# A change to a kernel

A Trainium2 kernel in raw Bass. Each change is traced through the code before it is run; then its result is given, and at the end why.

## The inputs

The reference program's inputs, by name, type and shape:

~~~text
x: float32 [4, 512, 512]
fside_BxS2xS2_0: float32 [4, 512, 512]
ctx_1024: float32 [4, 512, 256]
g_xattn: float32 [1]
g_ffn: float32 [1]
L0_ffn_gate_kernel: float32 [512, 8]
L0_ffn_wi_0: float32 [8, 512, 512]
L0_ffn_wi_1: float32 [8, 512, 512]
L0_ffn_wo: float32 [8, 512, 512]
~~~

## The kernel

This version passes the check below. Parts that the changes do not touch are left out, as marked.

~~~python
import concourse.bass as bass
from concourse import mybir
from concourse.alu_op_type import AluOpType as ALU
from contextlib import ExitStack
F32, BF16, F16 = mybir.dt.float32, mybir.dt.bfloat16, mybir.dt.float16
I32, U32 = mybir.dt.int32, mybir.dt.uint32
ACT = mybir.ActivationFunctionType
AX = mybir.AxisListType
P = 128
B, T, D = 4, 512, 512
I = 256
E, M, TOPK = 8, 512, 2
TJ = T // P
DC, IC, MC = D // P, I // P, M // P
NT = B * TJ
SLOT_TILES = B * T * TOPK // P + E - 1
IDX_COLS = SLOT_TILES + 3
ROW = D + E
EPS_Q, QMAX, EPS_LN = 1e-6, 127.0, 1e-5
MAGIC = 1.5 * 2.0 ** 23
KC = 3 * DC
KW = KC * M
LAST_LOWS = 6
RING = 4
SPLIT_SCALE = 2.0 ** 8
H_TOP = 2.0 ** 12
def program(nc, x, guw, dw, g_xattn, g_ffn, gate_kernel, wi_0, wi_1, wo, out):
    rows = nc.dram_tensor("token_rows", [B * T, ROW], F32, kind="Internal").ap()
# ... lines 29 to 36 left out
    with ctx:
        def sb(name, shape, dt):
            return ctx.enter_context(nc.sbuf_tensor(name, shape, dt))
        def pb(name):
            return ctx.enter_context(nc.psum_tensor(name, [P, 512], F32))
        experts = sb("experts", [P, E, KC, 2, M], F16)
        flat = experts[:].rearrange("p e k h n -> p (e k h n)").bitcast(F32)
        LATE = 3
        cursor = [(E - LATE) * KW]
        def early(words):
            at = cursor[0]
            cursor[0] += words
            assert cursor[0] <= E * KW
            return flat[:, at:at + words]
        X1 = early(TJ * D).rearrange("p (j d) -> p j d", d=D)
        W1 = early(TJ * D).rearrange("p (r d) -> p r d", d=D)
# ... lines 53 to 55 left out
        FREED = (cursor[0] - (E - LATE) * KW) // M
        XR = early(TJ * D).rearrange("p (j d) -> p j d", d=D)
        t2_words = early(8 * I)
        T2 = t2_words.rearrange("p (k i) -> p k i", i=I)
        XN2 = t2_words.rearrange("p (j d) -> p j d", d=D)
        A = early(TJ * I).rearrange("p (j i) -> p j i", i=I)
        W2 = early(TJ * I).rearrange("p (r i) -> p r i", i=I)
# ... lines 63 to 66 left out
        REGION = 3328
        region = sb("region", [P, REGION], F32)
        def part(at, words):
            assert at + words <= REGION
            return region[:, at:at + words]
        s1_row = part(0, D)
# ... lines 73 to 75 left out
        OT = part(1792, 2 * D).rearrange("p (s d) -> p s d", s=2)
# ... lines 77 to 80 left out
        RT = 8 * P + NT * IDX_COLS
# ... lines 82 to 86 left out
        G = part(0, 2 * ROW).rearrange("p (s c) -> p s c", s=2)
        YS = part(2 * ROW, D)
# ... lines 89 to 91 left out
        XT = ring[:, 0, :].bitcast(F16).rearrange("p (h c s) -> p h c s", h=2, c=DC)
        HT = ring[:, 1, :].bitcast(F16).rearrange("p (h c s) -> p h c s", h=2, c=MC)
        SIL, HH = ring[:, 2, :], ring[:, 3, :]
# ... lines 95 to 134 left out
        TV = [pb(f"TV{k}") for k in range(2)]
        TA = [pb(f"TA{k}") for k in range(2)]
        RB = [pb(f"RB{k}") for k in range(2)]
        AC = [pb(f"AC{k}") for k in range(2)]
        counts = dict(
            x1_in=(1, 0), w1_in=(1, 0), w2_in=(0, 1), xr_in=(0, 1), x_out_done=(0, 1), rows_done=(0, 1),
            var1_ready=(1, 0), sd1_ready=(1, 0), norm1_ready=(1, 0), xn1_ready=(TJ, 0),
            var2_ready=(0, 1), sd2_ready=(0, 1), norm2_ready=(0, 1), xn2_ready=(0, TJ),
            tv_full=(2 * DC, 2 * IC), tv_free=(2 * DC, 2 * IC),
            ta_full=(2 * DC, 2 * IC + TJ), ta_free=(2 * DC, 2 * IC + TJ), ac_full=(TJ, TJ), ac_free=(TJ, TJ),
            ratio1_ready=(1, 0), root1_ready=(1, 0), smooth1_ready=(1, 0),
            ratio2_ready=(0, 1), root2_ready=(0, 1), smooth2_ready=(0, 1),
            s1_row_full=(1, 0), s1_row_ready=(1, 0), inv1_full=(1, 0), rows2_full=(0, 1), s2_row_ready=(0, 1),
            w1_scaled=(TJ, 0), w2_scaled=(0, TJ), qx_ready=(1, 0), qw1_ready=(1, 0), qa_ready=(0, 1), qw2_ready=(0, 1),
            magic1_ready=(8, 0), magic2_ready=(0, 8), scale1_full=(1, 0), scale1_ready=(1, 0),
            scale2_full=(0, 1), scale2_ready=(0, 1), silu_ready=(TJ, 0), a_ready=(TJ, 0),
            x2_ready=(0, TJ), logits_full=(0, 1), logits_sb=(0, 1), logits_t_full=(0, 1),
            high_ready=(KC, 0), low_ready=(KC, 0),
        )
        names = """ident_zero consts_ready gates_in gate_in experts_split tanh_ready w_out_done v_chain v_passed pe_passed
            exp_ready diff_ready cw_row_ready mask_ready counts_full onehot_ready
            onehot_u_ready spare_full onehot_used slots_ready p_chain p_passed
            weight_taken xT_full xT_high xT_low h0_full h1_full sil_ready hh_ready
            h_scaled hT_full hT_high hT_low y_full ys_ready ys_free cw_ready scattered""".split()
        S = {n: ctx.enter_context(nc.semaphore(n)) for n in list(counts) + names}
        gathered = [ctx.enter_context(nc.semaphore(f"gathered{s}")) for s in range(2)]
        chunk_in = [ctx.enter_context(nc.semaphore(f"chunk_in{k}")) for k in range(RING)]
        block = ctx.enter_context(nc.Block())
        DMA_UNIT = {n: 16 for n in ("x1_in", "w1_in", "w2_in", "xr_in", "x_out_done", "rows_done")}
        class Values:
            def __init__(self):
                self.step, self.past = None, 0
            def enter(self, step, past):
                self.step, self.past = step, past
            def at(self, name, n):
                first, second = counts[name]
                unit = DMA_UNIT.get(name, 1)
                if self.past == 0:
                    return unit * n
                if self.past == B:
                    return unit * (first + (B - 1) * (first + second) + n)
                return self.step * (unit * (first + second)) + unit * (first + n)
        def steps(engine, body, values):
            values.enter(None, 0)
            body(0, None)
            with engine.Fori(0, B - 1) as b:
                values.enter(b, 1)
                body(b + 1, b)
            values.enter(None, B)
            body(None, B - 1)
        def cols(ap, n):
            return ap.unsqueeze(2).to_broadcast([P, ap.shape[1], n])
        expert_chunk = [[expert_v[k // DC][:, :, k % DC, :]] for k in range(KC)]
        @block.sync
        def _(sp):
            def chunk(e, k):
                sp.dma_start(ring[:, k % RING, :],
                             expert_v[k // DC][bass.ds(e, 1), :, k % DC, :].rearrange("a p n -> (a p) n")
                             ).then_inc(chunk_in[k % RING], 16)
            for k in range(RING):
                chunk(0, k)
            for k in range(RING, KC):
                sp.wait_ge(S["low_ready"], k - RING + 1)
                chunk(0, k)
            with sp.Fori(1, E) as e:
                for k in range(KC):
                    sp.wait_ge(S["low_ready"], e * KC + k - RING + 1)
                    chunk(e, k)
# ... lines 203 to 208 left out
        def low_part(engine, e, k, compute=nc.gpsimd):
            engine.wait_ge(S["high_ready"], e * KC + k + 1)
            at = experts[:, bass.ds(e, 1), k, :, :].rearrange("p a h n -> p (a h) n")
            compute.tensor_tensor(at[:, 1, :], ring[:, k % RING, :], at[:, 0, :],
                                  ALU.subtract).then_inc(S["low_ready"], 1)
        def split_turns(emit, engine, e, chunks, done=0):
            done, chunks = [done], done + chunks
            def some(n):
                for _ in range(min(n, chunks - done[0])):
                    emit(engine, e + done[0] // KC, done[0] % KC)
                    done[0] += 1
            return some
        def split_share(first, second):
            if second is None:
                return 0, 2 * KC
            return (B + 1, FREED) if first is None else (first + 1, KC)
        @block.vector
        def _(dve):
            V = nc.vector
            values = Values()
            chain = [0, 0]
            CHAIN = (12, 16)
            counts["v_chain"] = CHAIN
            def link(ins):
                chain[0] += 1
                ins.then_inc(S["v_chain"], 1)
                dve.wait_ge(S["v_chain"], values.at("v_chain", chain[0]))
            def gap():
                dve.sem_inc(S["v_passed"], 1)
            dve.sem_inc(S["tv_free"], 2)
            dve.sem_inc(S["ac_free"], 2)
            def body(first, second):
                chain[0] = 0
                at = values.at
                two = second is not None
                one = first is not None
                ac = [0]
                def statistics(h, tile_of, ready):
                    gap()
                    for j in range(TJ):
                        last = V.bn_stats(bst[:, h, j, :], tile_of(j))
                    link(last)
                    gap()
                    for j in range(TJ):
                        last = V.bn_aggr(mv[:, h, j, :], bst[:, h, j, :])
                    link(last)
                    V.tensor_scalar(var_eps[:, h, :], mv[:, h, :, 1], EPS_LN, None, ALU.add).then_inc(S[ready], 1)
                def normaliser(h, sd_ready, ready):
                    dve.wait_ge(S[sd_ready], at(sd_ready, 1))
                    link(V.reciprocal(rstd[:, h, :], sd[:, h, :]))
                    V.scalar_tensor_tensor(shift[:, h, :], mv[:, h, :, 0], -1.0, rstd[:, h, :],
                                           ALU.mult, ALU.mult).then_inc(S[ready], 1)
                def column_maxima(h, which, n):
                    for c in range(n):
                        dve.wait_ge(S["tv_full"], at("tv_full", tv[0] + 1))
                        V.tensor_reduce(amax[:, h, which, c:c + 1], TV[tv[0] % 2][:], axis=AX.X,
                                        op=ALU.max, apply_absolute_value=True).then_inc(S["tv_free"], 1)
                        tv[0] += 1
                def smoothing_ratio(h, n, ready):
                    dve.wait_ge(S["tv_free"], 2 + at("tv_free", tv[0]))
                    link(V.tensor_scalar(amax_c[:, h, :, 0:n], amax[:, h, :, 0:n], EPS_Q, None, ALU.max))
                    link(V.reciprocal(amax_r[:, h, 0:n], amax_c[:, h, 0, 0:n]))
                    V.tensor_tensor(ratio[:, h, 0:n], amax_c[:, h, 1, 0:n], amax_r[:, h, 0:n],
                                    ALU.mult).then_inc(S[ready], 1)
                def smoothing(h, n, root_ready, ready):
                    dve.wait_ge(S[root_ready], at(root_ready, 1))
                    link(V.tensor_scalar(smooth[:, h, 0, 0:n], smooth[:, h, 0, 0:n], EPS_Q, None, ALU.max))
                    V.reciprocal(smooth[:, h, 1, 0:n], smooth[:, h, 0, 0:n]).then_inc(S[ready], 1)
                def row_scales(h, which, tiles, ready):
                    link(V.tensor_reduce(rowmax[:, h, which, :], tiles, axis=AX.X, op=ALU.max,
                                         apply_absolute_value=True))
                    link(V.tensor_scalar(qscale[:, h, which, :], rowmax[:, h, which, :], EPS_Q, 1.0 / QMAX,
                                         ALU.max, ALU.mult))
                    V.reciprocal(qinv[:, h, which, :], qscale[:, h, which, :]).then_inc(S[ready], 1)
                tv = [0]
                if one:
                    dve.wait_ge(S["x1_in"], at("x1_in", 1))
                    statistics(0, lambda j: X1[:, j, :], "var1_ready")
                if two:
                    column_maxima(1, 1, IC)
                    column_maxima(1, 0, IC)
                    smoothing_ratio(1, IC, "ratio2_ready")
                if one:
                    normaliser(0, "sd1_ready", "norm1_ready")
                    column_maxima(0, 0, DC)
                if two:
                    smoothing(1, IC, "root2_ready", "smooth2_ready")
                    dve.wait_ge(S["s2_row_ready"], at("s2_row_ready", 1))
                    for j in range(TJ):
                        last = V.tensor_tensor(T2[:, 4 + j, :], A[:, j, :], RB[1][:, I:2 * I], ALU.mult)
                    link(last)
                    row_scales(1, 1, T2[:, 4:8, :], "qa_ready")
                if one:
                    column_maxima(0, 1, DC)
                    smoothing_ratio(0, DC, "ratio1_ready")
                if two:
                    dve.wait_ge(S["w2_scaled"], at("w2_scaled", TJ))
                    row_scales(1, 0, T2[:, 0:4, :], "qw2_ready")
                if one:
                    smoothing(0, DC, "root1_ready", "smooth1_ready")
                    dve.wait_ge(S["inv1_full"], at("inv1_full", 1))
                    for j in range(TJ):
                        last = V.tensor_tensor(T1[:, 4 + j, :], X1[:, j, :], RB[0][:], ALU.mult)
                    link(last)
                    row_scales(0, 1, T1[:, 4:8, :], "qx_ready")
                if two:
                    dve.wait_ge(S["scale2_ready"], at("scale2_ready", 1))
                    for j in range(TJ):
                        dve.wait_ge(S["ac_full"], at("ac_full", ac[0] + 1))
                        if j >= 2:
                            dve.wait_ge(S["x2_ready"], at("x2_ready", j - 1))
                        V.scalar_tensor_tensor(OT[:, j % 2, :], AC[j % 2][:], qscale[:, 1, 1, j:j + 1],
                                               w2_scale_row, ALU.mult, ALU.mult).then_inc(S["ac_free"], 1)
                        ac[0] += 1
                if one:
                    dve.wait_ge(S["w1_scaled"], at("w1_scaled", TJ))
                    row_scales(0, 0, T1[:, 0:4, :], "qw1_ready")
                if two:
                    dve.wait_ge(S["x2_ready"], at("x2_ready", TJ))
                    statistics(1, lambda j: XR[:, j, :], "var2_ready")
                if one:
                    dve.wait_ge(S["scale1_ready"], at("scale1_ready", 1))
                    for j in range(TJ):
                        dve.wait_ge(S["ac_full"], at("ac_full", ac[0] + 1))
                        V.scalar_tensor_tensor(T1[:, j, :], AC[j % 2][:], qscale[:, 0, 1, j:j + 1],
                                               w1_scale_row, ALU.mult, ALU.mult).then_inc(S["ac_free"], 1)
                        ac[0] += 1
                if two:
                    normaliser(1, "sd2_ready", "norm2_ready")
                    dve.wait_ge(S["logits_t_full"], at("logits_t_full", 1))
                    link(V.tensor_copy(logits[:].rearrange("p j e -> p (j e)"), AC[1][:, 0:TJ * E]))
                    gap()
                    for j in range(TJ):
# ... lines 342 to 346 left out
                    link(last)
                    V.tensor_copy(top[:, bass.ds(second * TJ, TJ), :], row_top[:])
                    link(V.tensor_copy(choice[:, bass.ds(second * TJ, TJ), :], row_top_i[:, :, 0:2]))
                want = (CHAIN[0] if one else 0) + (CHAIN[1] if two else 0)
                assert chain[0] <= want, chain[0]
                if chain[0] < want:
                    dve.sem_inc(S["v_chain"], want - chain[0])
            dve.wait_ge(S["consts_ready"], 1)
            steps(dve, body, values)
            dve.wait_ge(S["ac_free"], 2 + TJ * 2 * B)
            base = sum(CHAIN) * B
            chain[0] = 0
            def link(ins):
                chain[0] += 1
                ins.then_inc(S["v_chain"], 1)
                dve.wait_ge(S["v_chain"], base + chain[0])
            oh = [rt[k].rearrange("p e n -> p (e n)").rearrange("p (n e) -> p n e", e=E) for k in range(2)]
            diff, prob1, prob2, den = (tm[:, k, 0:NT] for k in (1, 2, 3, 4))
# ... lines 365 to 458 left out
            def take_weights(at, s, turn):
                dve.wait_ge(gathered[s], turn * 16)
                V.tensor_tensor(cwm, G[:, s, D:ROW], slot_onehot[:, bass.ds(at, 1), :].rearrange("p a e -> p (a e)"),
                                ALU.mult).then_inc(S["weight_taken"], 1)
# ... lines 463 to 480 left out
                V.tensor_scalar(hcap, hmax, 1e-30, 1.0 / H_TOP, ALU.max, ALU.mult).then_inc(S["v_chain"], 1)
# ... lines 482 to 485 left out
            def output(n):
                dve.wait_ge(S["y_full"], n)
                dve.wait_ge(S["ys_free"], n)
                V.tensor_scalar(YS, RB[0][:], cwy, None, ALU.mult).then_inc(S["ys_ready"], 1)
# ... lines 490 to 517 left out
        def _(act):
            C = nc.scalar
            values = Values()
            def load(dst, src, row, sem):
                act.dma_start(dst, src[bass.ds(row, 1)].rearrange("a p j d -> (a p) j d")).then_inc(S[sem], 16)
# ... lines 523 to 525 left out
            act.dma_start(gates[:, 1:2], g_ffn.unsqueeze(0).to_broadcast([P, 1])).then_inc(S["gates_in"], 16)
            act.dma_start(gate_sb[:], gate_kernel.rearrange("(c p) e -> p c e", p=P)).then_inc(S["gate_in"], 16)
            load(W2, dw_v, 0, "w2_in")
            load(XR, x_v, 0, "xr_in")
            act.sem_inc(S["ta_free"], 2)
            act.wait_ge(S["gates_in"], 32)
            C.activation(tanh_g[:], gates[:], ACT.Tanh).then_inc(S["tanh_ready"], 1)
            act.wait_ge(S["tanh_ready"], 1)
            def body(first, second):
                at = values.at
                one, two = first is not None, second is not None
                ta = [0]
                high = split_turns(high_part, act, *split_share(first, second))
                def evacuate(dst, bias):
                    act.wait_ge(S["ta_full"], at("ta_full", ta[0] + 1))
                    bank = TA[ta[0] % 2][:]
                    if len(dst.shape) == 3:
                        bank = bank.rearrange("p (c t) -> p c t", c=dst.shape[1])
                    C.activation(dst, bank, ACT.Copy, bias=bias).then_inc(S["ta_free"], 1)
                    ta[0] += 1
                def deviations(h, wait, ready):
                    act.wait_ge(S[wait], at(wait, 1))
                    C.activation(sd[:, h, :], var_eps[:, h, :], ACT.Sqrt).then_inc(S[ready], 1)
                def smooth_root(h, n, wait, ready):
                    act.wait_ge(S[wait], at(wait, 1))
                    C.activation(smooth[:, h, 0, 0:n], ratio[:, h, 0:n], ACT.Sqrt).then_inc(S[ready], 1)
                def normalise(h, wait, src, dst, ready):
                    act.wait_ge(S[wait], at(wait, 1))
                    for j in range(TJ):
                        C.activation(dst[:, j, :], src[:, j, :], ACT.Identity, bias=shift[:, h, j:j + 1],
                                     scale=rstd[:, h, j:j + 1]).then_inc(S[ready], 1)
                def round_rows(h, which, tiles, wait, ready):
                    act.wait_ge(S[wait], at(wait, 1))
                    for j in range(TJ):
                        C.activation(tiles[:, j, :], tiles[:, j, :], ACT.Copy, bias=MAGIC,
                                     scale=qinv[:, h, which, j:j + 1]).then_inc(S[ready], 1)
                if one:
                    deviations(0, "var1_ready", "sd1_ready")
                if two:
                    smooth_root(1, IC, "ratio2_ready", "root2_ready")
                high(2)
                if one:
                    normalise(0, "norm1_ready", X1, X1, "xn1_ready")
                if two:
                    act.wait_ge(S["rows2_full"], at("rows2_full", 1))
                    C.activation(s2_row, RB[1][:, 0:I], ACT.Copy).then_inc(S["s2_row_ready"], 1)
                    round_rows(1, 1, T2[:, 4:8, :], "qa_ready", "magic2_ready")
                    for c in range(IC):
                        evacuate(aqT[:, c, :], -MAGIC)
                high(3)
                if one:
                    smooth_root(0, DC, "ratio1_ready", "root1_ready")
                    act.wait_ge(S["s1_row_full"], at("s1_row_full", 1))
                    C.activation(s1_row, RB[0][:], ACT.Copy).then_inc(S["s1_row_ready"], 1)
                if two:
                    round_rows(1, 0, T2[:, 0:4, :], "qw2_ready", "magic2_ready")
                    load(W2, dw_v, (second + 1) % B, "w2_in")
                    for c in range(IC):
                        evacuate(w2qT[:, c, :], -MAGIC)
                    act.wait_ge(S["scale2_full"], at("scale2_full", 1))
                    C.activation(w2_scale_row, RB[1][:], ACT.Copy,
                                 scale=tanh_g[:, 0:1]).then_inc(S["scale2_ready"], 1)
                high(2)
                if one:
                    round_rows(0, 1, T1[:, 4:8, :], "qx_ready", "magic1_ready")
                    load(X1, x_v, (first + 1) % B, "x1_in")
                    for c in range(DC):
                        evacuate(xqT[:, c, :], -MAGIC)
                high(2)
                if one:
                    round_rows(0, 0, T1[:, 0:4, :], "qw1_ready", "magic1_ready")
                    load(W1, guw_v, (first + 1) % B, "w1_in")
                    for c in range(DC):
                        evacuate(w1qT[:, c, :], -MAGIC)
                    act.wait_ge(S["scale1_full"], at("scale1_full", 1))
                    C.activation(w1_scale_row, RB[0][:], ACT.Copy).then_inc(S["scale1_ready"], 1)
                if two:
                    deviations(1, "var2_ready", "sd2_ready")
                    act.dma_start(out_v[:, bass.ds(second * TJ, TJ), :], XR).then_inc(S["x_out_done"], 16)
                    normalise(1, "norm2_ready", XR, XN2, "xn2_ready")
                if one:
                    for j in range(TJ):
                        act.wait_ge(S["ac_free"], 2 + at("ac_free", (TJ if two else 0) + j + 1))
                        C.activation(T1[:, 4 + j, 0:I], T1[:, j, 0:I], ACT.Silu).then_inc(S["silu_ready"], 1)
                if two:
                    act.wait_ge(S["xn2_ready"], at("xn2_ready", TJ))
                    act.dma_start(rows_v[:, bass.ds(second * TJ, TJ), 0:D], XN2).then_inc(S["rows_done"], 16)
                    for j in range(TJ):
                        evacuate(xn2T[:, :, j * P:(j + 1) * P], 0.0)
                    act.wait_ge(S["logits_full"], at("logits_full", 1))
                    C.activation(logits_e[0:E, :], AC[0][0:E, :], ACT.Copy).then_inc(S["logits_sb"], 1)
                if not one:
                    act.wait_ge(S["x1_in"], 16 * (B + 1))
                    act.wait_ge(S["w1_in"], 16 * (B + 1))
                high(3 * KC)
                if two:
                    act.wait_ge(S["x_out_done"], at("x_out_done", 1))
                    load(XR, x_v, (second + 1) % B, "xr_in")
                    act.wait_ge(S["rows_done"], at("rows_done", 1))
            steps(act, body, values)
            act.wait_ge(S["diff_ready"], 1)
# ... lines 627 to 635 left out
            def x_high(at):
                act.wait_ge(S["xT_full"], at + 1)
                C.activation(XT[:, 0].rearrange("p c s -> p (c s)"), TV[0][:], ACT.Copy,
                             scale=SPLIT_SCALE).then_inc(S["xT_high"], 1)
            def silu(at):
                act.wait_ge(S["h0_full"], at + 1)
                C.activation(SIL, AC[0][:], ACT.Silu, scale=SPLIT_SCALE ** -2).then_inc(S["sil_ready"], 1)
            def h_high(at):
                act.wait_ge(S["hT_full"], at + 1)
                C.activation(HT[:, 0].rearrange("p c s -> p (c s)"), TV[1][:], ACT.Copy).then_inc(S["hT_high"], 1)
# ... lines 646 to 657 left out
        def _(pe):
            T_ = nc.tensor
            values = Values()
            pe.wait_ge(S["consts_ready"], 1)
            pe.wait_ge(S["gate_in"], 16)
            def body(first, second):
                at = values.at
                one, two = first is not None, second is not None
                tv, ta, ac = [0], [0], [0]
                def transposes(k, banks, full, free, tiles):
                    pe.wait_ge(S[free], 1 + at(free, k[0]))
                    for n, t in enumerate(tiles):
                        last = T_.transpose(banks[k[0] % 2][:, n * P:(n + 1) * P], t, ident[:])
                    last.then_inc(S[full], 1)
                    k[0] += 1
                def to_vector(tiles):
                    transposes(tv, TV, "tv_full", "tv_free", tiles)
                def to_scalar(tiles):
                    transposes(ta, TA, "ta_full", "ta_free", tiles)
                def chunks(tiles, n):
                    return [[tiles[:, j, c * P:(c + 1) * P] for j in range(TJ)] for c in range(n)]
                def spread(bank, at_col, col, n):
                    for c in range(n):
                        last = T_.matmul(bank[:, at_col + c * P:at_col + (c + 1) * P],
                                         col[:, c:c + 1].to_broadcast([P, P]), ident[:], start=True, stop=True)
                    return last
                def product(aT, wT, n):
                    for j in range(TJ):
                        pe.wait_ge(S["ac_free"], 1 + at("ac_free", ac[0]))
                        for c in range(n):
                            last = T_.matmul(AC[j % 2][:], aT[:, c, j * P:(j + 1) * P], wT[:, c, :],
                                             start=(c == 0), stop=(c == n - 1))
                        last.then_inc(S["ac_full"], 1)
                        ac[0] += 1
                if two:
                    pe.wait_ge(S["a_ready"], at("a_ready", 0))
                    for tiles in chunks(A, IC):
                        to_vector(tiles)
                    pe.wait_ge(S["w2_in"], at("w2_in", 1))
                    for tiles in chunks(W2, IC):
                        to_vector(tiles)
                if one:
                    pe.wait_ge(S["w1_in"], at("w1_in", 1))
                    for tiles in chunks(W1, DC):
                        to_vector(tiles)
                if two:
                    pe.wait_ge(S["smooth2_ready"], at("smooth2_ready", 1))
                    spread(RB[1], 0, smooth[:, 1, 0, :], IC)
                    spread(RB[1], I, smooth[:, 1, 1, :], IC).then_inc(S["rows2_full"], 1)
                if one:
                    pe.wait_ge(S["xn1_ready"], at("xn1_ready", TJ))
                    for tiles in chunks(X1, DC):
                        to_vector(tiles)
                if two:
                    pe.wait_ge(S["magic2_ready"], at("magic2_ready", TJ))
                    for tiles in chunks(T2[:, 4:8, :], IC):
                        to_scalar(tiles)
                if one:
                    pe.wait_ge(S["smooth1_ready"], at("smooth1_ready", 1))
                    spread(RB[0], 0, smooth[:, 0, 0, :], DC).then_inc(S["s1_row_full"], 1)
                    pe.wait_ge(S["s1_row_ready"], at("s1_row_ready", 1))
                    spread(RB[0], 0, smooth[:, 0, 1, :], DC).then_inc(S["inv1_full"], 1)
                if two:
                    pe.wait_ge(S["magic2_ready"], at("magic2_ready", 8))
                    for tiles in chunks(T2[:, 0:4, :], IC):
                        to_scalar(tiles)
                    spread(RB[1], 0, qscale[:, 1, 0, :], TJ).then_inc(S["scale2_full"], 1)
                    pe.wait_ge(S["ta_free"], 2 + at("ta_free", ta[0]))
                    product(aqT, w2qT, IC)
                if one:
                    pe.wait_ge(S["magic1_ready"], at("magic1_ready", TJ))
                    for tiles in chunks(T1[:, 4:8, :], DC):
                        to_scalar(tiles)
                    pe.wait_ge(S["magic1_ready"], at("magic1_ready", 8))
                    for tiles in chunks(T1[:, 0:4, :], DC):
                        to_scalar(tiles)
                    spread(RB[0], 0, qscale[:, 0, 0, :], TJ).then_inc(S["scale1_full"], 1)
                    pe.wait_ge(S["ta_free"], 2 + at("ta_free", ta[0]))
                    product(xqT, w1qT, DC)
                if two:
                    for j in range(TJ):
                        pe.wait_ge(S["xn2_ready"], at("xn2_ready", j + 1))
                        to_scalar([XN2[:, j, c * P:(c + 1) * P] for c in range(DC)])
                    pe.wait_ge(S["ta_free"], 2 + at("ta_free", ta[0]))
                    pe.wait_ge(S["ac_free"], 2 + at("ac_free", ac[0]))
                    for c in range(DC):
                        last = T_.matmul(AC[0][0:E, :], gate_sb[:, c, :], xn2T[:, c, :],
# ... lines 745 to 747 left out
                    pe.sem_inc(S["pe_passed"], 1)
# ... lines 749 to 774 left out
            def transpose_h():
                for c in range(MC):
                    last = T_.transpose(TV[1][:, c * P:(c + 1) * P], HH[:, c * P:(c + 1) * P], ident[:])
                last.then_inc(S["hT_full"], 1)
# ... lines 779 to 814 left out
        def _(pool):
            G_ = nc.gpsimd
# ... lines 817 to 826 left out
            G_.iota(token16[:], pattern=[[P, 2]], base=0, channel_multiplier=1, **imprecise)
            pool.wait_ge(S["ident_zero"], 2)
            G_.affine_select(out=upper[:], in_=upper[:], compare_op=ALU.is_gt, fill=0.0, base=0,
                             pattern=[[1, P]], channel_multiplier=-1)
            G_.affine_select(out=ident[:], in_=ident[:], compare_op=ALU.not_equal, fill=1.0, base=0,
                             pattern=[[-1, P]], channel_multiplier=1).then_inc(S["consts_ready"], 1)
            def body(first, second):
                at = values.at
                one, two = first is not None, second is not None
                low = split_turns(low_part, pool, *split_share(first, second))
                low(2)
                if two:
                    pool.wait_ge(S["s2_row_ready"], at("s2_row_ready", 1))
                    for j in range(TJ):
                        G_.tensor_tensor(T2[:, j, :], W2[:, j, :], s2_row, ALU.mult).then_inc(S["w2_scaled"], 1)
                low(3)
                if one:
                    pool.wait_ge(S["s1_row_ready"], at("s1_row_ready", 1))
                    for j in range(TJ):
                        G_.tensor_tensor(T1[:, j, :], W1[:, j, :], s1_row, ALU.mult).then_inc(S["w1_scaled"], 1)
                low(2)
                if two:
                    pool.wait_ge(S["xr_in"], at("xr_in", 1))
                    for j in range(TJ):
                        pool.wait_ge(S["ac_free"], 2 + at("ac_free", j + 1))
                        G_.tensor_tensor(XR[:, j, :], XR[:, j, :], OT[:, j % 2, :], ALU.add).then_inc(S["x2_ready"], 1)
                low(2)
                if one:
                    for j in range(TJ):
                        pool.wait_ge(S["silu_ready"], at("silu_ready", j + 1))
                        G_.tensor_tensor(A[:, j, :], T1[:, 4 + j, 0:I], T1[:, j, I:2 * I],
                                         ALU.mult).then_inc(S["a_ready"], 1)
                low(3 * KC)
            steps(pool, body, values)
            def take(dst, at, n):
                G_.tensor_copy(dst, slot_token[:, bass.ds(at, 1)]).then_inc(S["p_chain"], 1)
                pool.wait_ge(S["p_chain"], n)
                pool.sem_inc(S["p_passed"], 1)
            def gather(s):
                G_.indirect_dma_start(out=G[:, s, :], out_offset=None, in_=rows,
                                      in_offset=bass.IndirectOffsetOnAxis(ap=idx_gather[:, s:s + 1], axis=0),
                                      ).then_inc(gathered[s], 16)
            def scatter():
                G_.indirect_dma_start(out=out_rows, in_=YS, in_offset=None, compute_op=ALU.add,
                                      out_offset=bass.IndirectOffsetOnAxis(ap=idx_scatter[:, 0:1], axis=0),
                                      ).then_inc(S["scattered"], 16)
# ... lines 873 to 906 left out
_INS = ["x", "fside_BxS2xS2_0", "ctx_1024", "g_xattn", "g_ffn", "L0_ffn_gate_kernel", "L0_ffn_wi_0", "L0_ffn_wi_1", "L0_ffn_wo"]
def kernel(**inputs):
# ... lines 909 to 913 left out
    for name in _INS:
        a = np.ascontiguousarray(inputs[name])
        arrays[f"in_{name}"] = a
        args.append(nc.dram_tensor(f"in_{name}", a.shape, mybir.dt.from_np(a.dtype), kind="ExternalInput").ap())
    args.append(nc.dram_tensor("out", (B, T, D), F32, kind="ExternalOutput").ap())
# ... lines 919 to 921 left out
~~~

## The check

Each version is built for the chip and then run in the instruction-level simulator with its race detector on. The run must end, and the outputs must be finite and agree with the reference within bounds. A version can fail by a data race, a semaphore race, a deadlock, NaN or inf, wrong values, a read of memory that it has not written, or a refusal by the build. The simulator fills memory that was never written with NaN and refuses most reads of bytes that still belong to an earlier tile.

## Change 1, to the kernel above

~~~diff
--- before.py
+++ after.py
@@ -21,6 +21,7 @@
 KC = 3 * DC
 KW = KC * M
 LAST_LOWS = 6
+LEAD_SPLITS = 6
 RING = 4
 SPLIT_SCALE = 2.0 ** 8
 H_TOP = 2.0 ** 12
@@ -137,21 +138,23 @@
         RB = [pb(f"RB{k}") for k in range(2)]
         AC = [pb(f"AC{k}") for k in range(2)]
         counts = dict(
-            x1_in=(1, 0), w1_in=(1, 0), w2_in=(0, 1), xr_in=(0, 1), x_out_done=(0, 1), rows_done=(0, 1),
-            var1_ready=(1, 0), sd1_ready=(1, 0), norm1_ready=(1, 0), xn1_ready=(TJ, 0),
-            var2_ready=(0, 1), sd2_ready=(0, 1), norm2_ready=(0, 1), xn2_ready=(0, TJ),
-            tv_full=(2 * DC, 2 * IC), tv_free=(2 * DC, 2 * IC),
-            ta_full=(2 * DC, 2 * IC + TJ), ta_free=(2 * DC, 2 * IC + TJ), ac_full=(TJ, TJ), ac_free=(TJ, TJ),
-            ratio1_ready=(1, 0), root1_ready=(1, 0), smooth1_ready=(1, 0),
-            ratio2_ready=(0, 1), root2_ready=(0, 1), smooth2_ready=(0, 1),
-            s1_row_full=(1, 0), s1_row_ready=(1, 0), inv1_full=(1, 0), rows2_full=(0, 1), s2_row_ready=(0, 1),
-            w1_scaled=(TJ, 0), w2_scaled=(0, TJ), qx_ready=(1, 0), qw1_ready=(1, 0), qa_ready=(0, 1), qw2_ready=(0, 1),
-            magic1_ready=(8, 0), magic2_ready=(0, 8), scale1_full=(1, 0), scale1_ready=(1, 0),
-            scale2_full=(0, 1), scale2_ready=(0, 1), silu_ready=(TJ, 0), a_ready=(TJ, 0),
-            x2_ready=(0, TJ), logits_full=(0, 1), logits_sb=(0, 1), logits_t_full=(0, 1),
-            high_ready=(KC, 0), low_ready=(KC, 0),
+            x1_in=(1, 0, 0), w1_in=(1, 0, 0), w2_in=(0, 1, 0), xr_in=(0, 0, 1),
+            x_out_done=(0, 0, 1), rows_done=(0, 0, 1),
+            var1_ready=(1, 0, 0), sd1_ready=(1, 0, 0), norm1_ready=(1, 0, 0), xn1_ready=(TJ, 0, 0),
+            var2_ready=(0, 0, 1), sd2_ready=(0, 0, 1), norm2_ready=(0, 0, 1), xn2_ready=(0, 0, TJ),
+            tv_full=(2 * DC, IC, IC), tv_free=(2 * DC, IC, IC),
+            ta_full=(0, 2 * DC, 2 * IC + TJ), ta_free=(0, 2 * DC, 2 * IC + TJ),
+            ac_full=(0, TJ, TJ), ac_free=(0, TJ, TJ),
+            ratio1_ready=(0, 1, 0), root1_ready=(0, 1, 0), smooth1_ready=(0, 1, 0),
+            ratio2_ready=(0, 0, 1), root2_ready=(0, 0, 1), smooth2_ready=(0, 0, 1),
+            s1_row_full=(0, 1, 0), s1_row_ready=(0, 1, 0), inv1_full=(0, 1, 0),
+            rows2_full=(0, 0, 1), s2_row_ready=(0, 0, 1), w1_scaled=(0, TJ, 0), w2_scaled=(0, 0, TJ),
+            qx_ready=(0, 1, 0), qw1_ready=(0, 1, 0), qa_ready=(0, 0, 1), qw2_ready=(0, 0, 1),
+            magic1_ready=(0, 8, 0), magic2_ready=(0, 0, 8), scale1_full=(0, 1, 0), scale1_ready=(0, 1, 0),
+            scale2_full=(0, 0, 1), scale2_ready=(0, 0, 1), silu_ready=(0, TJ, 0), a_ready=(0, TJ, 0),
+            x2_ready=(0, 0, TJ), logits_full=(0, 0, 1), logits_sb=(0, 0, 1), logits_t_full=(0, 0, 1),
         )
-        names = """ident_zero consts_ready gates_in gate_in experts_split tanh_ready w_out_done v_chain v_passed pe_passed
+        names = """high_ready low_ready ident_zero consts_ready gates_in gate_in experts_split tanh_ready w_out_done v_chain v_passed pe_passed
             exp_ready diff_ready cw_row_ready mask_ready counts_full onehot_ready
             onehot_u_ready spare_full onehot_used slots_ready p_chain p_passed
             weight_taken xT_full xT_high xT_low h0_full h1_full sil_ready hh_ready
@@ -162,26 +165,24 @@
         block = ctx.enter_context(nc.Block())
         DMA_UNIT = {n: 16 for n in ("x1_in", "w1_in", "w2_in", "xr_in", "x_out_done", "rows_done")}
         class Values:
-            def __init__(self):
-                self.step, self.past = None, 0
-            def enter(self, step, past):
-                self.step, self.past = step, past
+            def enter(self, loop_step, whole):
+                self.loop_step, self.whole = loop_step, whole
             def at(self, name, n):
-                first, second = counts[name]
                 unit = DMA_UNIT.get(name, 1)
-                if self.past == 0:
-                    return unit * n
-                if self.past == B:
-                    return unit * (first + (B - 1) * (first + second) + n)
-                return self.step * (unit * (first + second)) + unit * (first + n)
+                before = unit * (sum(c * w for c, w in zip(counts[name], self.whole)) + n)
+                if self.loop_step is None:
+                    return before
+                return self.loop_step * (unit * sum(counts[name])) + before
         def steps(engine, body, values):
-            values.enter(None, 0)
-            body(0, None)
+            values.enter(None, (0, 0, 0))
+            body(0, None, None)
+            values.enter(None, (1, 0, 0))
+            body(1, 0, None)
             with engine.Fori(0, B - 1) as b:
-                values.enter(b, 1)
-                body(b + 1, b)
-            values.enter(None, B)
-            body(None, B - 1)
+                values.enter(b, (2, 1, 0))
+                body(b + 2, b + 1, b)
+            values.enter(None, (B + 1, B, B - 1))
+            body(None, None, B - 1)
         def cols(ap, n):
             return ap.unsqueeze(2).to_broadcast([P, ap.shape[1], n])
         expert_chunk = [[expert_v[k // DC][:, :, k % DC, :]] for k in range(KC)]
@@ -218,16 +219,16 @@
                     emit(engine, e + done[0] // KC, done[0] % KC)
                     done[0] += 1
             return some
-        def split_share(first, second):
+        def split_share(lead, first, second):
             if second is None:
-                return 0, 2 * KC
-            return (B + 1, FREED) if first is None else (first + 1, KC)
+                return (0, LEAD_SPLITS, 0) if first is None else (0, 2 * KC - LEAD_SPLITS, LEAD_SPLITS)
+            return (B + 1, FREED, 0) if first is None else (first + 1, KC, 0)
         @block.vector
         def _(dve):
             V = nc.vector
             values = Values()
-            chain = [0, 0]
-            CHAIN = (12, 16)
+            chain = [0]
+            CHAIN = (3, 8, 15)
             counts["v_chain"] = CHAIN
             def link(ins):
                 chain[0] += 1
@@ -237,11 +238,10 @@
                 dve.sem_inc(S["v_passed"], 1)
             dve.sem_inc(S["tv_free"], 2)
             dve.sem_inc(S["ac_free"], 2)
-            def body(first, second):
+            def body(lead, first, second):
                 chain[0] = 0
                 at = values.at
-                two = second is not None
-                one = first is not None
+                ahead, one, two = (row is not None for row in (lead, first, second))
                 ac = [0]
                 def statistics(h, tile_of, ready):
                     gap()
@@ -281,17 +281,9 @@
                                          ALU.max, ALU.mult))
                     V.reciprocal(qinv[:, h, which, :], qscale[:, h, which, :]).then_inc(S[ready], 1)
                 tv = [0]
-                if one:
-                    dve.wait_ge(S["x1_in"], at("x1_in", 1))
-                    statistics(0, lambda j: X1[:, j, :], "var1_ready")
                 if two:
                     column_maxima(1, 1, IC)
-                    column_maxima(1, 0, IC)
                     smoothing_ratio(1, IC, "ratio2_ready")
-                if one:
-                    normaliser(0, "sd1_ready", "norm1_ready")
-                    column_maxima(0, 0, DC)
-                if two:
                     smoothing(1, IC, "root2_ready", "smooth2_ready")
                     dve.wait_ge(S["s2_row_ready"], at("s2_row_ready", 1))
                     for j in range(TJ):
@@ -299,13 +291,12 @@
                     link(last)
                     row_scales(1, 1, T2[:, 4:8, :], "qa_ready")
                 if one:
-                    column_maxima(0, 1, DC)
                     smoothing_ratio(0, DC, "ratio1_ready")
+                    smoothing(0, DC, "root1_ready", "smooth1_ready")
                 if two:
                     dve.wait_ge(S["w2_scaled"], at("w2_scaled", TJ))
                     row_scales(1, 0, T2[:, 0:4, :], "qw2_ready")
                 if one:
-                    smoothing(0, DC, "root1_ready", "smooth1_ready")
                     dve.wait_ge(S["inv1_full"], at("inv1_full", 1))
                     for j in range(TJ):
                         last = V.tensor_tensor(T1[:, 4 + j, :], X1[:, j, :], RB[0][:], ALU.mult)
@@ -323,6 +314,11 @@
                 if one:
                     dve.wait_ge(S["w1_scaled"], at("w1_scaled", TJ))
                     row_scales(0, 0, T1[:, 0:4, :], "qw1_ready")
+                    column_maxima(1, 0, IC)
+                if ahead:
+                    dve.wait_ge(S["x1_in"], at("x1_in", 1))
+                    statistics(0, lambda j: X1[:, j, :], "var1_ready")
+                    normaliser(0, "sd1_ready", "norm1_ready")
                 if two:
                     dve.wait_ge(S["x2_ready"], at("x2_ready", TJ))
                     statistics(1, lambda j: XR[:, j, :], "var2_ready")
@@ -335,6 +331,10 @@
                         ac[0] += 1
                 if two:
                     normaliser(1, "sd2_ready", "norm2_ready")
+                if ahead:
+                    column_maxima(0, 0, DC)
+                    column_maxima(0, 1, DC)
+                if two:
                     dve.wait_ge(S["logits_t_full"], at("logits_t_full", 1))
                     link(V.tensor_copy(logits[:].rearrange("p j e -> p (j e)"), AC[1][:, 0:TJ * E]))
                     gap()
@@ -347,14 +347,11 @@
                     link(last)
                     V.tensor_copy(top[:, bass.ds(second * TJ, TJ), :], row_top[:])
                     link(V.tensor_copy(choice[:, bass.ds(second * TJ, TJ), :], row_top_i[:, :, 0:2]))
-                want = (CHAIN[0] if one else 0) + (CHAIN[1] if two else 0)
-                assert chain[0] <= want, chain[0]
-                if chain[0] < want:
-                    dve.sem_inc(S["v_chain"], want - chain[0])
+                assert chain[0] == sum(c for c, here in zip(CHAIN, (ahead, one, two)) if here), chain[0]
             dve.wait_ge(S["consts_ready"], 1)
             steps(dve, body, values)
             dve.wait_ge(S["ac_free"], 2 + TJ * 2 * B)
-            base = sum(CHAIN) * B
+            base = sum(CHAIN) * B + CHAIN[0]
             chain[0] = 0
             def link(ins):
                 chain[0] += 1
@@ -531,11 +528,11 @@
             act.wait_ge(S["gates_in"], 32)
             C.activation(tanh_g[:], gates[:], ACT.Tanh).then_inc(S["tanh_ready"], 1)
             act.wait_ge(S["tanh_ready"], 1)
-            def body(first, second):
+            def body(lead, first, second):
                 at = values.at
-                one, two = first is not None, second is not None
+                ahead, one, two = (row is not None for row in (lead, first, second))
                 ta = [0]
-                high = split_turns(high_part, act, *split_share(first, second))
+                high = split_turns(high_part, act, *split_share(lead, first, second))
                 def evacuate(dst, bias):
                     act.wait_ge(S["ta_full"], at("ta_full", ta[0] + 1))
                     bank = TA[ta[0] % 2][:]
@@ -559,24 +556,23 @@
                     for j in range(TJ):
                         C.activation(tiles[:, j, :], tiles[:, j, :], ACT.Copy, bias=MAGIC,
                                      scale=qinv[:, h, which, j:j + 1]).then_inc(S[ready], 1)
-                if one:
-                    deviations(0, "var1_ready", "sd1_ready")
                 if two:
                     smooth_root(1, IC, "ratio2_ready", "root2_ready")
-                high(2)
-                if one:
-                    normalise(0, "norm1_ready", X1, X1, "xn1_ready")
+                if one:
+                    smooth_root(0, DC, "ratio1_ready", "root1_ready")
+                high(1)
                 if two:
                     act.wait_ge(S["rows2_full"], at("rows2_full", 1))
                     C.activation(s2_row, RB[1][:, 0:I], ACT.Copy).then_inc(S["s2_row_ready"], 1)
+                if one:
+                    act.wait_ge(S["s1_row_full"], at("s1_row_full", 1))
+                    C.activation(s1_row, RB[0][:], ACT.Copy).then_inc(S["s1_row_ready"], 1)
+                high(2)
+                if two:
                     round_rows(1, 1, T2[:, 4:8, :], "qa_ready", "magic2_ready")
                     for c in range(IC):
                         evacuate(aqT[:, c, :], -MAGIC)
-                high(3)
-                if one:
-                    smooth_root(0, DC, "ratio1_ready", "root1_ready")
-                    act.wait_ge(S["s1_row_full"], at("s1_row_full", 1))
-                    C.activation(s1_row, RB[0][:], ACT.Copy).then_inc(S["s1_row_ready"], 1)
+                high(1)
                 if two:
                     round_rows(1, 0, T2[:, 0:4, :], "qw2_ready", "magic2_ready")
                     load(W2, dw_v, (second + 1) % B, "w2_in")
@@ -591,10 +587,10 @@
                     load(X1, x_v, (first + 1) % B, "x1_in")
                     for c in range(DC):
                         evacuate(xqT[:, c, :], -MAGIC)
-                high(2)
-                if one:
                     round_rows(0, 0, T1[:, 0:4, :], "qw1_ready", "magic1_ready")
                     load(W1, guw_v, (first + 1) % B, "w1_in")
+                high(2)
+                if one:
                     for c in range(DC):
                         evacuate(w1qT[:, c, :], -MAGIC)
                     act.wait_ge(S["scale1_full"], at("scale1_full", 1))
@@ -602,7 +598,12 @@
                 if two:
                     deviations(1, "var2_ready", "sd2_ready")
                     act.dma_start(out_v[:, bass.ds(second * TJ, TJ), :], XR).then_inc(S["x_out_done"], 16)
+                if ahead:
+                    deviations(0, "var1_ready", "sd1_ready")
+                if two:
                     normalise(1, "norm2_ready", XR, XN2, "xn2_ready")
+                if ahead:
+                    normalise(0, "norm1_ready", X1, X1, "xn1_ready")
                 if one:
                     for j in range(TJ):
                         act.wait_ge(S["ac_free"], 2 + at("ac_free", (TJ if two else 0) + j + 1))
@@ -617,6 +618,7 @@
                 if not one:
                     act.wait_ge(S["x1_in"], 16 * (B + 1))
                     act.wait_ge(S["w1_in"], 16 * (B + 1))
+                    act.wait_ge(S["tv_free"], 2 + at("tv_free", 0))
                 high(3 * KC)
                 if two:
                     act.wait_ge(S["x_out_done"], at("x_out_done", 1))
@@ -660,9 +662,9 @@
             values = Values()
             pe.wait_ge(S["consts_ready"], 1)
             pe.wait_ge(S["gate_in"], 16)
-            def body(first, second):
+            def body(lead, first, second):
                 at = values.at
-                one, two = first is not None, second is not None
+                ahead, one, two = (row is not None for row in (lead, first, second))
                 tv, ta, ac = [0], [0], [0]
                 def transposes(k, banks, full, free, tiles):
                     pe.wait_ge(S[free], 1 + at(free, k[0]))
@@ -693,31 +695,18 @@
                     pe.wait_ge(S["a_ready"], at("a_ready", 0))
                     for tiles in chunks(A, IC):
                         to_vector(tiles)
-                    pe.wait_ge(S["w2_in"], at("w2_in", 1))
-                    for tiles in chunks(W2, IC):
-                        to_vector(tiles)
-                if one:
-                    pe.wait_ge(S["w1_in"], at("w1_in", 1))
-                    for tiles in chunks(W1, DC):
-                        to_vector(tiles)
-                if two:
                     pe.wait_ge(S["smooth2_ready"], at("smooth2_ready", 1))
                     spread(RB[1], 0, smooth[:, 1, 0, :], IC)
                     spread(RB[1], I, smooth[:, 1, 1, :], IC).then_inc(S["rows2_full"], 1)
-                if one:
-                    pe.wait_ge(S["xn1_ready"], at("xn1_ready", TJ))
-                    for tiles in chunks(X1, DC):
-                        to_vector(tiles)
-                if two:
-                    pe.wait_ge(S["magic2_ready"], at("magic2_ready", TJ))
-                    for tiles in chunks(T2[:, 4:8, :], IC):
-                        to_scalar(tiles)
                 if one:
                     pe.wait_ge(S["smooth1_ready"], at("smooth1_ready", 1))
                     spread(RB[0], 0, smooth[:, 0, 0, :], DC).then_inc(S["s1_row_full"], 1)
                     pe.wait_ge(S["s1_row_ready"], at("s1_row_ready", 1))
                     spread(RB[0], 0, smooth[:, 0, 1, :], DC).then_inc(S["inv1_full"], 1)
                 if two:
+                    pe.wait_ge(S["magic2_ready"], at("magic2_ready", TJ))
+                    for tiles in chunks(T2[:, 4:8, :], IC):
+                        to_scalar(tiles)
                     pe.wait_ge(S["magic2_ready"], at("magic2_ready", 8))
                     for tiles in chunks(T2[:, 0:4, :], IC):
                         to_scalar(tiles)
@@ -734,6 +723,16 @@
                     spread(RB[0], 0, qscale[:, 0, 0, :], TJ).then_inc(S["scale1_full"], 1)
                     pe.wait_ge(S["ta_free"], 2 + at("ta_free", ta[0]))
                     product(xqT, w1qT, DC)
+                    pe.wait_ge(S["w2_in"], at("w2_in", 1))
+                    for tiles in chunks(W2, IC):
+                        to_vector(tiles)
+                if ahead:
+                    pe.wait_ge(S["w1_in"], at("w1_in", 1))
+                    for tiles in chunks(W1, DC):
+                        to_vector(tiles)
+                    pe.wait_ge(S["xn1_ready"], at("xn1_ready", TJ))
+                    for tiles in chunks(X1, DC):
+                        to_vector(tiles)
                 if two:
                     for j in range(TJ):
                         pe.wait_ge(S["xn2_ready"], at("xn2_ready", j + 1))
@@ -830,11 +829,10 @@
                              pattern=[[1, P]], channel_multiplier=-1)
             G_.affine_select(out=ident[:], in_=ident[:], compare_op=ALU.not_equal, fill=1.0, base=0,
                              pattern=[[-1, P]], channel_multiplier=1).then_inc(S["consts_ready"], 1)
-            def body(first, second):
+            def body(lead, first, second):
                 at = values.at
-                one, two = first is not None, second is not None
-                low = split_turns(low_part, pool, *split_share(first, second))
-                low(2)
+                ahead, one, two = (row is not None for row in (lead, first, second))
+                low = split_turns(low_part, pool, *split_share(lead, first, second))
                 if two:
                     pool.wait_ge(S["s2_row_ready"], at("s2_row_ready", 1))
                     for j in range(TJ):
@@ -850,7 +848,8 @@
                     for j in range(TJ):
                         pool.wait_ge(S["ac_free"], 2 + at("ac_free", j + 1))
                         G_.tensor_tensor(XR[:, j, :], XR[:, j, :], OT[:, j % 2, :], ALU.add).then_inc(S["x2_ready"], 1)
-                low(2)
+                low(1)
+                low(1)
                 if one:
                     for j in range(TJ):
                         pool.wait_ge(S["silu_ready"], at("silu_ready", j + 1))
~~~

### Trace

1. The diff in order, without judgement.
 - `LEAD_SPLITS = 6` is a new constant.
 - `counts` becomes triples (lead, first, second); `high_ready` and `low_ready` move to `names`.
 - `Values.at` and `steps` now run two prologue steps, a loop and one tail.
 - `split_share` takes three rows and returns (expert, chunks, done).
 - DVE: `CHAIN = (3, 8, 15)`; `column_maxima(1, 0, IC)` moves to the first stage; statistics, normaliser and the h=0 maxima move to the lead stage; `base` gains `CHAIN[0]`, and the assert demands equality.
 - ACT: roots, `s1_row`, `deviations(0, ...)`, `normalise(0, ...)` and the `high` turns are reordered; a `tv_free` wait joins the `if not one:` block.
 - PE: the W2 transposes move to the first stage, the W1 and X1 transposes to the lead stage.
 - Pool: the `low` turns are regrouped.

2. Values by hand, with B = 4 and DC = 4, IC = 2. `x1_in=(1,0,0)`: step (0,None,None) gives at(1) = 16; step (1,0,None) gives 16*(1+1) = 32; loop b=0 with whole (2,1,0) gives 48; b=2 gives 2*16+48 = 80. The tail's whole (5,4,3) agrees with three loop trips: leads 2+3 = 5, firsts 1+3 = 4, seconds 3. The arithmetic of `at` is consistent.

3. Does TV production match consumption in order? PE sends A (2), W2 (2), W1 (4), X1 (4); DVE takes (1,1) 2, (1,0) 2, (0,0) 4, (0,1) 4. Each section is even, so `tv[0] % 2` starts at bank 0 on both sides. Totals are 12 per full trip, equal to 8+2+2. In step (1,0,None) `smoothing_ratio(0)` waits for 2 + 8 = 10 `tv_free`, which the lead's eight reductions plus the initial 2 supply. This order closes.

4. Is `amax[:, 1, 0]` overwritten too early? The second stage reads it in `smoothing_ratio(1, ...)`, followed by a `link` wait, before the first stage's `column_maxima(1, 0, IC)` in the same DVE trip. The link orders the read before the write.

5. Does `v_chain` add up? Lead: two links in `statistics` and one in `normaliser`, 3. First: 2 in the ratio, 1 in smoothing, 1 after T1, 2+2 in row scales, 8. Second: 2+1+1+2+2 = 8, statistics 2, normaliser 1, logits copy 1, the `link(last)` and the final copy, 14 printed; five lines there are left out, so the fifteenth cannot be seen. Open, and the verdict does not rest on it.

6. Expert splits. Step 0: `(0, 6, 0)` makes `chunks` 6. Step 1: `(0, 18, 6)` makes done 6 and chunks 24. Then 12 per loop trip, and `(5, FREED)` in the tail. Expert indices are 0, 0..1, then first+1 = 2, 3, 4 in the loop. `high` and `low` use the same share, and in step 0 the ACT turns 1+2+1+... reach 6 where ring chunks arrive. `low_part` waits for `high_ready` k+1, and the sync queue waits for `low_ready` k-3. No circular wait appears among them.

7. ACT in step (0,None,None). Here `ahead` is True, `one` and `two` are False. Instructions in order: high(1), high(2), high(1), the remaining turns, `deviations(0, "var1_ready", "sd1_ready")`, `normalise(0, ...)`. `var1_ready` comes from DVE after `x1_in` >= 16; `norm1_ready` follows `sd1_ready`. All of these can run. The next block reads:
 `if not one:` / `act.wait_ge(S["x1_in"], 16 * (B + 1))`.

8. When was that block emitted before the change? In the earlier form the prologue was body(0, None) with first = 0, so `one` was True and the block appeared only in the tail. Now the first prologue passes first = None, so `not one` is True there as well. The wait is for 16*5 = 80.

9. Can `x1_in` reach 80 while ACT stands there? The printed increments are `load(X1, x_v, (first + 1) % B, "x1_in")`, inside `if one:`, on ACT itself, after this wait in program order, in steps where first exists. The initial load must lie in the omitted lines 523 to 525 before the body. The lead counts need exactly one load up front: `at("x1_in", 1)` is 16 in step 0, and each first stage adds the next. That leaves the semaphore at 16 against 80. Even one load on each of the three omitted lines would give only 48. The same holds for `w1_in`, whose reload is also under `if one:` on ACT.

10. Could another engine relieve it? In step (1,0,None) DVE runs `smoothing_ratio(0, ...)`, increments `ratio1_ready`, then waits for `root1_ready`, which only ACT's `smooth_root` in step 1 gives. PE waits for `smooth1_ready`, which depends on that. Pool finishes its six splits in step 0, then in step 1 `low(3)` can request chunk 6, whose `high_ready` 7 is ACT's step 1. Sync waits for `low_ready` beyond 6. Every engine ends behind ACT.

11. Remaining places, briefly. The new `tv_free` wait in step 0 is 2 + 0, already met by `dve.sem_inc(S["tv_free"], 2)`; in the tail it is 2 + 12*3 + 12 - 2 in effect: 5*8 + 4*2 + 3*2 = 54, so 56, supplied by the completed maxima. It comes after the blocking waits and does not help them.

12. Does a race precede the stall? In step 0, `bn_stats` reads X1 before ACT's in-place `normalise`: the chain links, `var1_ready`, `sd1_ready` and `norm1_ready` lie between them. PE transposes X1 after `xn1_ready` and W1 after `w1_in`; TV reuse waits on `tv_free`. Nothing unordered shows in that short stretch.

13. Weighing. The equality assert over partly hidden links is a possible build stop but nothing printed contradicts 15. The wait for 80 on `x1_in` in the first prologue is met on every schedule, with its remaining increments queued behind it on the same engine. The forecast is a hang in the first step, with ACT holding all the other engines.

Verdict before the run: it deadlocks (chance of passing: 2 in 100).

### Result

The version deadlocked.

~~~text
DeadlockException: Deadlock detected!
simulate(): machine quiescent with 61 timeline(s) still parked — deadlock:
  core 0 I-1621: parked on SemWait { wait: SyncWait { sync_type: semaphore, id: 122, ant_name: Some("smooth1_ready"), wait_mode: sem_ge_imm, wait_value: Some(1), wait_reg: None }, receive_overhead_ns: 29 }
  core 0 I-189: parked on SemWait { wait: SyncWait { sync_type: semaphore, id: 121, ant_name: Some("root1_ready"), wait_mode: sem_ge_imm, wait_value: Some(1), wait_reg: None }, receive_overhead_ns: 7 }
[cut]
~~~

## Trying a fix

Steps 8 to 10 found it: the message's root1_ready and smooth1_ready waits, each for 1, stand behind ACT's x1_in wait for 80; the rest is cut. The tail guard needs `not (ahead or one)`. Three further wait cycles are mended by reordering ACT and PE.

~~~diff
--- before.py
+++ after.py
@@ -559,6 +559,4 @@
                 if two:
                     smooth_root(1, IC, "ratio2_ready", "root2_ready")
-                if one:
-                    smooth_root(0, DC, "ratio1_ready", "root1_ready")
                 high(1)
                 if two:
@@ -566,4 +564,5 @@
                     C.activation(s2_row, RB[1][:, 0:I], ACT.Copy).then_inc(S["s2_row_ready"], 1)
                 if one:
+                    smooth_root(0, DC, "ratio1_ready", "root1_ready")
                     act.wait_ge(S["s1_row_full"], at("s1_row_full", 1))
                     C.activation(s1_row, RB[0][:], ACT.Copy).then_inc(S["s1_row_ready"], 1)
@@ -596,10 +595,9 @@
                     act.wait_ge(S["scale1_full"], at("scale1_full", 1))
                     C.activation(w1_scale_row, RB[0][:], ACT.Copy).then_inc(S["scale1_ready"], 1)
+                if ahead:
+                    deviations(0, "var1_ready", "sd1_ready")
                 if two:
                     deviations(1, "var2_ready", "sd2_ready")
                     act.dma_start(out_v[:, bass.ds(second * TJ, TJ), :], XR).then_inc(S["x_out_done"], 16)
-                if ahead:
-                    deviations(0, "var1_ready", "sd1_ready")
-                if two:
                     normalise(1, "norm2_ready", XR, XN2, "xn2_ready")
                 if ahead:
@@ -616,5 +614,5 @@
                     act.wait_ge(S["logits_full"], at("logits_full", 1))
                     C.activation(logits_e[0:E, :], AC[0][0:E, :], ACT.Copy).then_inc(S["logits_sb"], 1)
-                if not one:
+                if not (ahead or one):
                     act.wait_ge(S["x1_in"], 16 * (B + 1))
                     act.wait_ge(S["w1_in"], 16 * (B + 1))
@@ -721,10 +719,10 @@
                     for tiles in chunks(T1[:, 0:4, :], DC):
                         to_scalar(tiles)
+                    pe.wait_ge(S["w2_in"], at("w2_in", 1))
+                    for tiles in chunks(W2, IC):
+                        to_vector(tiles)
                     spread(RB[0], 0, qscale[:, 0, 0, :], TJ).then_inc(S["scale1_full"], 1)
                     pe.wait_ge(S["ta_free"], 2 + at("ta_free", ta[0]))
                     product(xqT, w1qT, DC)
-                    pe.wait_ge(S["w2_in"], at("w2_in", 1))
-                    for tiles in chunks(W2, IC):
-                        to_vector(tiles)
                 if ahead:
                     pe.wait_ge(S["w1_in"], at("w1_in", 1))
~~~

The guard now holds only in the tail. PE's W2 transposes precede `product(xqT, w1qT, DC)`, whose third tile needs `ac_free` from DVE, itself waiting for W2's `tv_full`. ACT gives `s2_row_ready` before waiting for `ratio1_ready`, and `sd1_ready` before waiting for `var2_ready`; DVE needs those orders. Counts and bank parity stay, and W2's two transposes find both TV banks free. The risk is a race in left-out lines or shared buffers; every printed wait closes. Chance of passing: 82 in 100.

The patched version passed the check.

The pass bears out the patched order in simulation; it was not run on a chip. No run tested any hunk alone, so the three further cycles rest on the code. The patch cures the fault and keeps the three-stage pipeline, but `scale1_full` now also waits behind `w2_in`. "The tail guard needs `not (ahead or one)`" is too strong: `not ahead` suffices. "W2's two transposes" are two groups of four.

## Why change 1 failed

The rule comes from the code: an in-order queue cannot pass a wait whose increments lie behind it, and two queues must not each wait for what the other gives later. Before the change the first prologue had a `first`, so the guard held only in the tail, after every reload had been issued. A chip would hang too; the Trainium skill's page on debugging hangs names unsatisfiable semaphore waits as a cause.

The trace in hindsight. The forecast was right, by the real cause. Steps 8 and 9 decided it. Step 9 rests on left-out lines 523 to 525 for the initial loads.
Step 3, "This order closes", is false: W2's transposes follow `product(xqT, w1qT, DC)`, which needs `ac_free` that DVE gives only after `column_maxima(1, 0, IC)`; the patched version lacks this cycle.
Step 11, "2 + 12*3 + 12 - 2", is 48; the true threshold is 2 + 54 = 56, as its second sum gives.
The two loop-trip cycles, over `s2_row_ready` with `ratio1_ready` and over `sd1_ready` with `var2_ready`, were never traced. Step 5's fifteenth link is settled: the program was built, so the equality assert held.

To carry over. When a pipeline gains a stage, re-evaluate each `not one` style guard in every prologue step, and walk the queues together through each prologue step, a loop trip and the tail, looking for cycles of waits among two or more of them.
